# A change to a kernel

A Trainium2 kernel in raw Bass. Each change is traced through the code before it is run; then its result is given, and at the end why.

## The inputs

The reference program's inputs, by name, type and shape:

~~~text
x: float32 [12500, 32]
src: int32 [400000]
dst: int32 [400000]
edge_attr_16: float32 [400000, 16]
edge_attr_32: float32 [400000, 32]
L0_gnn_w1a: float32 [48, 96]
L0_gnn_b1a: float32 [96]
L0_gnn_w1b: float32 [96, 96]
L0_gnn_b1b: float32 [96]
L0_gnn_w2a: float32 [128, 48]
L0_gnn_b2a: float32 [48]
L0_gnn_w2b: float32 [48, 32]
L0_gnn_b2b: float32 [32]
L1_gnn_eps: float32 [1]
~~~

## The kernel

This version passes the check below. Parts that the changes do not touch are left out, as marked.

~~~python
from collections import namedtuple
from contextlib import ExitStack
import concourse.bass as bass
from concourse import mybir
P = 128
WINDOW = 48
WINDOW_SHARE_BITS = 16
WINDOW_SHARE = -(-(1 << WINDOW_SHARE_BITS) // WINDOW)
TILES = 5
CHUNK = TILES * P
SLOTS = 5
ROW_PAD = SLOTS
PIECE = 14
PITCH = 16
PIECE_SHARE_BITS = 16
PIECE_SHARE = -(-(1 << PIECE_SHARE_BITS) // PIECE)
PICK_SLOTS = (0, 1, 2, 3, 4)
LN_EPS = 1e-5
# ... lines 19 to 24 stand in the diff
Pick = namedtuple("Pick", "slot tile row place")
# ... lines 26 to 32 stand in the diff
Turn = namedtuple("Turn", "half offset")
def number(turn):
    return 2 * turn.half + turn.offset
def odd(turn):
    return turn.offset % 2
# ... lines 38 to 42 left out
def spread(ap, count, axis):
    shape = list(ap.shape)
    shape.insert(axis, count)
    return ap.unsqueeze(axis).broadcast_to(shape)
# ... lines 47 to 51 left out
def gnn_kernel(nc, x, src_cols, src_picks, dst_cols, dst_rows, edge16, edge32, w1a, b1a, w1b_t, b1b,
               w2a, b2a, w2b, b2b, eps, out):
    N, D = x.shape
    EDGE_ROWS = edge16.shape[1]
    D_EDGE = EDGE_ROWS // TILES
    PICK_ROW = P - D
    CHUNKS = edge16.shape[0]
    H1 = b1a.shape[0]
    H2 = b2a.shape[0]
    NP = 125
    BLOCKS = N // NP
    ITERS = CHUNKS // SLOTS
    SUMS = H1 + 1
    H2C = H2 + 1
    R_PAD = 64
    PSUM_COLS = 512
    LN_BLOCKS = 20
    LN_STEPS = BLOCKS // LN_BLOCKS
    GROUP = P // D
    GROUPS = BLOCKS // GROUP
# ... lines 72 to 74 left out
    BATCHES = BLOCKS // BATCH
    PAIRS = BATCH // 2
    AHEAD = 3
    PIECES = BLOCKS // PIECE
    HIGH_BITS = 12
    SUMMANDS = 2 * D + 2
# ... lines 81 to 87 stand in the diff
    assert NP * BLOCKS == N and ITERS * SLOTS == CHUNKS and LN_BLOCKS * LN_STEPS == BLOCKS
    assert TILES // 2 * D_EDGE == 32 and TILES % 2
    assert GROUP * GROUPS == BLOCKS and BATCH * BATCHES == BLOCKS and LN_BLOCKS % BATCH == 0
    assert (WINDOW - 1) * WINDOW_SHARE < 1 << WINDOW_SHARE_BITS and ITERS < P and H2C <= R_PAD and BATCH * H2C <= PSUM_COLS
    assert PIECES >= 3 and STEP_GROUPS == SLOTS and LN_STEPS >= 3 and PITCH <= WINDOW
    assert PITCH * D <= PSUM_COLS and EDGE_ROWS < PICK_ROW and PIECE <= PITCH == BLOCKS - (PIECES - 1) * PIECE
    assert all(block * PIECE_SHARE >> PIECE_SHARE_BITS == block // PIECE for block in range(BLOCKS))
    assert all(end % BATCH == 0 for end in LATE_ENDS) and LATE_ENDS[-1] == BLOCKS and PAIRS * NP <= PSUM_COLS and BATCHES % OUT_PARTS == 0 and BATCH * P <= PSUM_COLS
    projected_rows = nc.dram_tensor("projected_rows", [N, H1], F32, kind="Internal").ap()
    hidden_rows = nc.dram_tensor("hidden_rows", [N, D], F32, kind="Internal").ap()
    base_rows = nc.dram_tensor("base_rows", [ITERS, ROW_PAD], I32, kind="Internal").ap()
    base_line = nc.dram_tensor("base_line", [ITERS, SLOTS], F32, kind="Internal").ap()
    owner_rows = nc.dram_tensor("owner_rows", [ITERS, PICK_ROWS, P], F32, kind="Internal").ap()
    far_rows = nc.dram_tensor("far_rows", [ITERS, ROW_PAD], I32, kind="Internal").ap()
    with ExitStack() as ctx:
        def sb(name, shape, dt=F32, scope=None):
            return (scope or ctx).enter_context(nc.sbuf_tensor(name, shape, dt))
        def sem(name):
            return ctx.enter_context(nc.semaphore(name))
        nodes = sb("nodes", [P, BLOCKS, D])
        hidden = sb("hidden", [P, BLOCKS, D])
        part_high = sb("part_high", [P, BLOCKS * D], F32R)
        part_low = sb("part_low", [P, BLOCKS * D], F32R)
        stats = sb("stats", [P, 4, BLOCKS])
        sums = sb("sums", [P, SUM_COLS])
        w_edge = sb("w_edge", [P, TILES, H1])
# ... lines 114 to 123 left out
        window_i = sb("window_i", [P, WINDOW], I32)
        window_f = sb("window_f", [P, WINDOW])
        piece_i = sb("piece_i", [P, PIECES], I32)
        minus_piece = sb("minus_piece", [P, PIECES])
# ... lines 128 to 134 stand in the diff
        far_i = sb("far_i", [P, ROW_PAD], I32)
        far_n = sb("far_n", [P, ROW_PAD], I32)
        bases = sb("bases", [1, ITERS * ROW_PAD], I32)
        fars = sb("fars", [1, ITERS * ROW_PAD], I32)
# ... lines 139 to 143 left out
        places_now = sb("places_now", [P, 2, PICK_ROWS])
        def index(k, parity):
            return indices[:, parity, k, :]
        edges = sb("edges", [P, 2 * SLOTS, TILES * D])
        def slots_of(parity):
# ... lines 149 to 156 stand in the diff
        owner_in = sb("owner_in", [P, PICK_ROWS, P])
        wide_rows = [sb(f"wide_rows{s}", [P, P]) for s in range(WIDES)]
        banks = ctx.enter_context(nc.psum_tensor("banks", [P, 8 * PSUM_COLS], F32))
        bank = [banks[:, k * PSUM_COLS:(k + 1) * PSUM_COLS] for k in range(8)]
# ... lines 161 to 178 left out
        owners_in = [[sem("owners_in0")], [sem(f"owners_in1_{parity}") for parity in range(2)]]
        x_view = x.rearrange("(p b) f -> p b f", b=BLOCKS)
        out_view = out.rearrange("(p b) f -> p b f", b=BLOCKS)
        projected_view = projected_rows.rearrange("(p b) f -> p b f", b=BLOCKS)
        hidden_view = hidden_rows.rearrange("(p b) f -> p b f", b=BLOCKS)
# ... lines 184 to 186 left out
        assert SCRATCH <= SUM_COLS
# ... lines 188 to 194 left out
        codes = whole.bitcast(F32).rearrange("p (i r) -> p i r", r=PICK_ROWS)
# ... lines 196 to 200 left out
        def rows_of_batch(picks, b):
            rows = [pick.row for pick in picks if pick.slot in BATCH_SLOTS[b]]
# ... lines 203 to 252 left out
        def segments(blocks):
            for j in range(PIECES):
                piece = piece_blocks(j)
                first, last = max(piece.start, blocks.start), min(piece.stop, blocks.stop)
# ... lines 257 to 270 left out
        def subtract_high(engine, blocks, high, p):
            for j, of_piece, of_step in segments(blocks):
                whole_blocks = slice(blocks.start + of_step.start, blocks.start + of_step.stop)
                last = engine.tensor_tensor(piece_of(part_low, j)[:, :, of_piece].rearrange("p f b -> p b f"),
                                            hidden[0:NP, whole_blocks, :], high[:, of_step, :], ALU.subtract)
            last.then_inc(p["split"], 1)
        def copy_high(blocks, high, p):
            for j, of_piece, of_step in segments(blocks):
                last = nc.scalar.copy(piece_of(part_high, j)[:, :, of_piece].rearrange("p f b -> p b f"),
                                      high[:, of_step, :])
            last.then_inc(p["high_copied"], 1)
# ... lines 282 to 293 left out
        def prepare(scope):
# ... lines 295 to 303 left out
            edge_weights_in = sem("edge_weights_in")
# ... lines 305 to 342 left out
            def copy_projected(copy, on, g, done):
# ... lines 344 to 346 left out
                copy(projected[0:NP, g % ROW_SLOTS, :, :],
                     bank[2 + g % 2][0:NP, 0:GROUP * H1].rearrange("p (j n) -> p j n", n=H1)).then_inc(done, 1)
            with nc.Block() as block:
                @block.sync
                def _(sp):
# ... lines 352 to 357 left out
                    for j in range(GROUP):
                        sp.dma_start(w_msg[j * D:(j + 1) * D, j, :], w1a[0:D, :]).then_inc(diagonals_in, 16)
# ... lines 360 to 362 left out
                    sp.dma_start(w1b_ext_t[0:H1, 0:H1], w1b_t).then_inc(mean_weights_in, 16)
                    sp.dma_start(w1b_ext_t[0:H1, H1:SUMS], b1b.unsqueeze(1)).then_inc(mean_weights_in, 16)
                    sp.dma_start(w2a_low[0:H1, :], w2a[D:D + H1, :]).then_inc(mean_weights_in, 16)
# ... lines 366 to 381 left out
                def _(act):
                    def copy_turned(g):
# ... lines 384 to 386 left out
                        nc.scalar.copy(hidden_t[:, g % 2, 0:NP], bank[g % 2][:, 0:NP]).then_inc(turned_copied, 1)
                    def copy_self(g):
                        act.wait_ge(self_products, g + 1)
                        nc.scalar.copy(self_part[0:NP, g * GROUP:(g + 1) * GROUP, :],
                                       bank[4 + g % 2][0:NP, 0:GROUP * H2].rearrange("p (j n) -> p j n", n=H2)
                                       ).then_inc(self_copied, 1)
                    act.dma_start(bias_all[:, :], b1a.partition_broadcast(P)).then_inc(bias_in, 16)
                    act.wait_ge(diagonals_clear, 4)
# ... lines 395 to 403 stand in the diff
                    for step in range(LEAD):
                        root(act, step, norm)
                    for step in range(LN_STEPS):
                        ahead = step + LEAD
                        for n, g in enumerate(groups_of(step)):
# ... lines 409 to 411 left out
                            if g and by_scalar(g - 1):
                                copy_projected(nc.scalar.copy, act, g - 1, moved_by_scalar)
# ... lines 414 to 419 left out
                            if g == TURN_CODES_AFTER:
                                act.wait_ge(codes_turned, 2)
                                nc.scalar.copy(owner_in[0:ITERS, 0:FIRST_CODES, :].rearrange("p r e -> p (r e)"),
                                               bank[6][0:ITERS, 0:FIRST_CODES * P]).then_inc(codes_copied, 1)
                                nc.scalar.copy(owner_in[0:ITERS, FIRST_CODES:PICK_ROWS, :].rearrange("p r e -> p (r e)"),
                                               bank[7][0:ITERS, 0:(PICK_ROWS - FIRST_CODES) * P]
# ... lines 426 to 430 left out
                    nc.scalar.copy(sums[:, 0:SCRATCH_EDGES], zero_col[:, 0:1].broadcast_to([P, SCRATCH_EDGES]))
                    act.wait_ge(edge_weights_in, 16 * N_EDGE_WEIGHTS)
                @block.gpsimd
                def _(pool):
# ... lines 435 to 437 left out
                    nc.gpsimd.memset(w_edge[:, :, :], 0.0).then_inc(diagonals_clear, 1)
# ... lines 439 to 443 left out
                    nc.gpsimd.iota(window_i[:, :], pattern=[[1, WINDOW]], base=0,
# ... lines 445 to 451 left out
                    nc.gpsimd.memset(w_mean[H1:SUMS, H2:H2C], 1.0).then_inc(tail_fills, 1)
                    pool.wait_ge(tail_fills, 1)
                    nc.gpsimd.memset(sums[:, SCRATCH:SUM_COLS], 0.0).then_inc(tail_fills, 1)
                    for k in range(SLOTS):
                        nc.gpsimd.memset(message[k][:, :, H1:SUMS], 1.0).then_inc(tail_fills, 1)
# ... lines 457 to 461 left out
                def _(pe):
# ... lines 463 to 471 left out
                    for g in range(GROUPS):
# ... lines 473 to 493 left out
                        if g == TURN_CODES_AFTER - 1:
                            pe.wait_ge(codes_ready, 1)
                            for pick in sorted(PICK_TABLE, key=lambda pick: pick.row):
# ... lines 497 to 499 left out
                                turn_codes = nc.tensor.transpose(to[0:ITERS, column:column + P],
                                                                 codes[:, :, pick.place], ident[:, :])
                                if pick.row in (FIRST_CODES - 1, PICK_ROWS - 1):
                                    turn_codes.then_inc(codes_turned, 1)
                @block.vector
                def _(dve):
                    def add_bias(to, of):
                        return nc.vector.tensor_tensor(to, of, spread(bias_all[0:NP, :], GROUP, 1), ALU.add)
                    def list_picks():
                        by_place = picked_source.rearrange("p (i r) -> p i r", r=PICK_ROWS)
# ... lines 510 to 512 left out
                        nc.vector.tensor_copy(by_place[:, :, SLOTS:PICK_ROWS],
                                              sources_by_iter[:, :, 1:4:2, TILES - 2]).then_inc(division, 1)
                    def divide():
                        dve.wait_ge(division, 2)
                        nc.vector.tensor_scalar(whole, picked_source, 1.0 / BLOCKS, 0.5 / BLOCKS - 0.5, ALU.mult,
                                                ALU.add).then_inc(division, 1)
                        dve.wait_ge(division, 3)
                        nc.vector.scalar_tensor_tensor(out=rest, in0=whole, scalar=float(-BLOCKS), in1=picked_source,
                                                       op0=ALU.mult, op1=ALU.add).then_inc(division, 1)
                    def correct():
                        dve.wait_ge(division, 4)
                        nc.vector.tensor_scalar(carry, rest, float(BLOCKS), None, ALU.is_ge).then_inc(division, 1)
                        dve.wait_ge(division, 5)
                        nc.vector.scalar_tensor_tensor(out=block_of, in0=carry, scalar=float(-BLOCKS), in1=rest,
# ... lines 527 to 541 left out
                                                       ).then_inc(codes_ready, 1)
                    def place():
                        nc.vector.scalar_tensor_tensor(out=places[:, :, :].rearrange("p i r -> p (i r)"),
                                                       in0=picked_source, scalar=float(-PIECE), in1=block_of,
                                                       op0=ALU.mult, op1=ALU.add).then_inc(places_ready, 1)
# ... lines 547 to 553 stand in the diff
                    for step in range(LEAD):
                        dve.wait_ge(x_in[step], ROWS_MOVED)
                        centre(dve, step, norm)
                    dve.wait_ge(bias_in, 16)
                    for step in range(LEAD):
# ... lines 559 to 588 left out
        def sum_near_windows(layer, scope):
            width, row, table = (SUMS, H1, projected_rows) if layer == 0 else (2 * D, D, hidden_rows)
            edge_in = sem(f"edge_in{layer}")
            gather_in = gathers_in[layer]
            multiplied = sem("multiplied") if layer == 0 else None
# ... lines 594 to 600 left out
            picks = LAYER_PICKS[layer]
            PICKS = [len(some) for some in picks]
            ROUND = sum(PICKS)
# ... lines 604 to 611 left out
            picks_copied = sem("picks_copied") if layer == 0 else None
# ... lines 613 to 622 left out
            if layer:
# ... lines 624 to 631 left out
                onehot_r = sb("onehot_r", [P, SLOTS, TILES, WINDOW], F32R, scope=scope)
            owner_hot = sb(f"owner_hot{layer}", [P, PIECES * PICKS[1] * P], F32R, scope=scope)
            hot_cols, placed_cols = SLOTS * TILES * WINDOW, 2 * PITCH * D
            if layer == 0:
# ... lines 636 to 638 left out
                onehots = flat[:, 0:hot_cols].rearrange("p (k t w) -> p k t w", k=SLOTS, w=WINDOW)
# ... lines 640 to 644 left out
            owner_homes = [owner_in] if layer == 0 else [owner_in, hidden[:, :, :].rearrange("p b f -> p (b f)")[
                :, placed_cols:placed_cols + PICK_ROWS * P].rearrange("p (r e) -> p r e", e=P)]
            def owners_of(turn):
                return owner_homes[odd(turn) if layer else 0]
            def wait_for_owners(act, turn):
                if layer == 0:
                    act.wait_ge(owners_in[0][0], 16 * number(turn) + 16)
                else:
                    act.wait_ge(owners_in[1][odd(turn)], 16 * (turn.half + turn.offset // 2) + 16)
            placed_halves = placed_flat.rearrange("p (s f b) -> p s f b", s=2, f=D)
            placed_rows = [placed_halves[:, half, :, :] for half in range(2)]
            def batch_hot(b, parity):
                first = PIECES * P * sum(pick.slot < BATCH_SLOTS[b][0] for pick in picks[1])
                rows = rows_of_batch(picks[parity], b)
                return owner_hot[0:NP, first:first + PIECES * P * (rows.stop - rows.start)]
            def pick_hot(pick, j, parity):
                b = BATCH_OF_SLOT[pick.slot]
                hots = batch_hot(b, parity).rearrange("p (j s e) -> p j s e", j=PIECES, e=P)
                return hots[:, j, pick.row - rows_of_batch(picks[parity], b).start, :]
# ... lines 664 to 670 stand in the diff
            window_banks = (3, 4)
            FRONT = TILES // 2
            FRONT_ROWS = FRONT * D_EDGE
            FRONT_HOMES = ((0, 1), (1, 2))
            LAST_HOMES = (0, 2)
            def parity_of(k, turn):
                return (odd(turn) + k) % 2
            def front_product(k, turn, half):
                return bank[FRONT_HOMES[parity_of(k, turn)][half]][:, 0:FRONT * H1]
            def both_fronts(k, turn):
                start = FRONT_HOMES[parity_of(k, turn)][0] * PSUM_COLS
# ... lines 682 to 687 stand in the diff
            def window_home(k, turn):
                return window_banks[parity_of(k, turn)]
            placed_home = [n % 2 for n in range(ROUND)]
            ramp = {home: bank[home][:, PSUM_COLS - WINDOW:PSUM_COLS] for home in window_banks}
# ... lines 692 to 694 left out
            def picks_of(k, turn):
                return [n for n, pick in enumerate(picks[odd(turn)]) if pick.slot == k]
            def tiles_in(k, parity):
                return TILES - sum(pick.slot == k for pick in picks[parity])
            def picks_before(turn):
                return before(turn, *PICKS)
            def place_in_round(n, turn):
                return n + (PICKS[0] if odd(turn) else 0)
            def out_blocks(part):
                return slice(part * BLOCKS // OUT_PARTS, (part + 1) * BLOCKS // OUT_PARTS)
            def picks_ahead(k, turn):
                if layer == 0:
                    return sum(pick.slot < k - 1 for pick in picks[odd(turn)]) - (k == 0)
                return sum(pick.slot < k for pick in picks[odd(turn)])
            def at(turn, k):
                return step_on(turn, k // SLOTS), k % SLOTS
            FIRST, BEFORE_LAST, LAST = Turn(0, 0), Turn(0, ITERS - 2), Turn(0, ITERS - 1)
            HALVES = (ITERS - 1) // 2
            with nc.Block(no_gpsimd_drain=True) as block:
                @block.sync
                def _(sp):
                    def exchange_bounds():
                        sp.wait_ge(bounds_ready, 2)
                        sp.dma_start(base_line, low[0:ITERS, :]).then_inc(bounds_out, 16)
                        sp.dma_start(base_rows, low_i[0:ITERS, :]).then_inc(bounds_out, 16)
                        sp.dma_start(far_rows, far_n[0:ITERS, :]).then_inc(bounds_out, 16)
                        sp.wait_ge(bounds_out, 48)
                        sp.dma_start(base_all[:, :], base_line.rearrange("i s -> (i s)").partition_broadcast(P)
                                     ).then_inc(bounds_in, 16)
                        sp.dma_start(bases[:, :], base_rows.rearrange("i s -> (i s)").unsqueeze(0)
                                     ).then_inc(bounds_in, 16)
# ... lines 726 to 732 stand in the diff
                                     edge32[0:SLOTS, :, :, :].rearrange("k p t d -> p k (t d)")).then_inc(edge_in, 16)
                    if layer == 0:
                        sp.wait_ge(owners_out, ROWS_MOVED)
                        load_owners(0, owner_in, owners_in[0][0])
# ... lines 737 to 739 left out
                    if layer == 0:
# ... lines 741 to 744 left out
                        for j in range(2):
                            sp.dma_start(w_out[j * R_PAD:j * R_PAD + H2, j, :], w2b).then_inc(late_weights_in, 16)
                            sp.dma_start(w_out[j * R_PAD + H2:j * R_PAD + H2C, j, :],
                                         b2b.unsqueeze(0)).then_inc(late_weights_in, 16)
                    if layer == 0:
                        with sp.Fori(0, ITERS - 1) as i:
                            sp.wait_ge(squares_up, NBATCHES * i + NBATCHES)
                            load_owners(i + 1, owner_in, owners_in[0][0])
                    else:
                        def load_second_next(turn):
                            i = number(turn)
                            sp.wait_ge(squares_up, NBATCHES * i + NBATCHES)
                            load_owners(i + 2, owners_of(turn), owners_in[1][odd(turn)])
# ... lines 758 to 760 left out
                        load_second_next(Turn(0, ITERS - 3))
# ... lines 762 to 768 left out
                def _(pool):
                    def gathers(k, turn, first=False):
                        i = number(turn)
                        pool.wait_ge(rectified, SLOTS * i + (k + 1))
                        if not first:
                            pool.wait_ge(indexed, i)
                            pool.wait_ge(pieces_summed, picks_before(turn) + (ROUND + picks_ahead(k, turn)))
                        pool.sem_inc(opened, 1)
                        for t in range(tiles_in(k, odd(turn))):
                            if t == tiles_in(k, odd(turn)) // 2 and not first:
                                pool.wait_ge(halves_summed, picks_before(turn) + (picks_ahead(k, turn) + 1))
                                pool.sem_inc(opened, 1)
                            pool.indirect_dma_start(
                                gathered_rows(k, row)[:, t, :], None, table,
                                bass.IndirectOffsetOnAxis(ap=index(k, odd(turn))[:, t:t + 1], axis=0)
# ... lines 784 to 791 left out
                def _(pe):
                    def sum_pieces(n, turn):
                        pick, home = picks[odd(turn)][n], place_in_round(n, turn)
                        pe.wait_ge(owners_hot[BATCH_OF_SLOT[pick.slot]], number(turn) + 1)
                        pe.wait_ge(pieces_placed, picks_before(turn) + (n + ROUND + 1 - since(pick_home, home)))
                        for m, (j, part) in enumerate(products_of_a_pick):
                            rows = piece_of(part, j)
                            last = nc.tensor.matmul(
                                bank[pick_home[home]][:, 0:PITCH * D].rearrange(
                                    "p (f b) -> p f b", b=PITCH)[:, :, 0:rows.shape[2]],
                                pick_hot(pick, j, odd(turn)), rows,
                                start=(m == 0), stop=(m == len(products_of_a_pick) - 1))
                            if m == len(products_of_a_pick) // 2 - 1:
                                last.then_inc(halves_summed, 1)
                        last.then_inc(pieces_summed, 1)
                    def turn_pick(n, turn):
                        pe.wait_ge(picked, picks_before(turn) + (n + ROUND + 1))
                        pe.wait_ge(picks_copied, picks_before(turn) + (n + ROUND))
                        nc.tensor.transpose(bank[7][:, 0:P], wide_rows[wide_home[place_in_round(n, turn)]][:, :],
                                            ident[:, :]).then_inc(picks_turned, 1)
                    def edge_products(k, turn):
                        i = number(turn)
                        pe.wait_ge(edge_in, 16 * i + 16)
                        pe.wait_ge(rectified, SLOTS * i + (k + SLOTS - 1))
                        pe.wait_ge(added, SLOTS * i + (k + SLOTS))
                        for half in range(2):
                            rows = slice(half * FRONT_ROWS, (half + 1) * FRONT_ROWS)
# ... lines 819 to 827 stand in the diff
                        pe.wait_ge(hot, SLOTS * i + (k + 1))
                        pe.wait_ge(summed, SLOTS * i + (k + SLOTS + 1 - len(window_banks)))
                        for t in range(TILES):
                            last = nc.tensor.matmul(bank[window_home(k, turn)][0:summands, 0:WINDOW],
                                                    summand(k, t), onehot[k][:, t, :],
                                                    start=(t == 0), stop=(t == TILES - 1))
                        last.then_inc(windows, 1)
                    def chunks(turn, first=False, last=False):
                        for k in range(SLOTS):
                            if not (last and k + LOOK >= SLOTS):
                                later, slot = at(turn, k + LOOK)
                                for n in picks_of(slot, later):
                                    sum_pieces(n, later)
                            if layer == 0 and not (last and k + 1 >= SLOTS):
                                later, slot = at(turn, k + 1)
# ... lines 843 to 853 stand in the diff
                    if layer == 0:
                        pe.sem_inc(multiplied, SLOTS)
                        pe.sem_inc(picks_turned, ROUND)
                        pe.wait_ge(mean_weights_in, 16 * N_MEAN_WEIGHTS)
                        nc.tensor.matmul(bank[window_banks[1]][0:SUMS, 0:H2], w1b_ext_t[0:H1, :], w2a_low[0:H1, :],
                                         start=True, stop=True).then_inc(w_mean_made, 1)
                    for k in range(LOOK):
                        for n in picks_of(k, FIRST):
                            sum_pieces(n, FIRST)
                    if layer == 0:
                        for k in range(2):
                            for n in picks_of(k, FIRST):
                                turn_pick(n, FIRST)
# ... lines 867 to 873 left out
                    chunks(LAST, last=True)
                    scatter(SLOTS - 1, LAST)
                    if layer:
                        pe.wait_ge(summed, SLOTS * ITERS + SLOTS)
                        for q in range(BATCHES):
                            if q >= len(bank):
                                pe.wait_ge(joined, q - len(bank) + 1)
                            for j in range(BATCH):
                                last = nc.tensor.transpose(bank[q % len(bank)][0:NP, j * P:(j + 1) * P],
                                                           sums[:, q * BATCH + j:N:BLOCKS], ident[:, :])
                            last.then_inc(turned, 1)
                @block.scalar
                def _(act):
                    def make_hots(b, turn):
                        i, past = number(turn), step_on(turn, -1)
                        used = [n for k in BATCH_SLOTS[b] for n in picks_of(k, past)]
                        wait_for_owners(act, turn)
                        act.wait_ge(pieces_summed, picks_before(past) + (ROUND + used[-1] + 1))
                        whole_batch = batch_hot(b, odd(turn))
                        hots = whole_batch.rearrange("p (j e) -> p j e", j=PIECES)
                        rows = owners_of(turn)[0:NP, rows_of_batch(picks[odd(turn)], b), :].rearrange("p r e -> p (r e)")
                        for j in range(PIECES):
                            last = nc.scalar.activation(hots[:, j, :], rows, ACT.Square,
                                                        bias=minus_piece[0:NP, j:j + 1], scale=1.0)
                        last.then_inc(squares_up, 1)
                        act.wait_ge(squares_up, NBATCHES * i + (b + 1))
                        nc.scalar.activation(whole_batch, whole_batch.bitcast(F32), ACT.Relu, bias=1.0,
# ... lines 901 to 909 stand in the diff
                        act.wait_ge(windows, SLOTS * i + (k + 1))
                        if layer:
                            act.wait_ge(rows_split, SLOTS * i + (k + 1))
                            nc.scalar.activation(message_parts[:, k, :, 0:2 * D], message[k][:, :, 0:2 * D],
                                                 ACT.Relu).then_inc(rectified, 1)
                        else:
# ... lines 916 to 929 stand in the diff
                            act.dma_start(edges[:, slots, :],
                                          edge32[bass.ds(SLOTS * i, SLOTS), :, :, :].rearrange("k p t d -> p k (t d)")
                                          ).then_inc(edge_in, 16)
                    def chunks(turn, last=False):
                        for k in range(SLOTS):
                            rectify(k, turn)
                            if k == 0 and not last:
                                load_edges(step_on(turn, 1))
                            if layer == 0 and not (last and k + 2 >= SLOTS):
                                later, slot = at(turn, k + 2)
                                for n in picks_of(slot, later):
                                    copy_pick(n, later)
                            if not last:
# ... lines 943 to 946 left out
                    if layer == 0:
                        act.sem_inc(picks_copied, ROUND)
# ... lines 949 to 951 left out
                        nc.scalar.copy(sums[:, SCRATCH_EDGES:SCRATCH_ROWS],
                                       zero_col[:, 0:1].broadcast_to([P, SCRATCH_ROWS - SCRATCH_EDGES])
                                       ).then_inc(cleared_low, 1)
                        for k in range(2):
                            for n in picks_of(k, FIRST):
# ... lines 957 to 965 left out
                    chunks(LAST, last=True)
                @block.vector
                def _(dve):
                    def find_extremes():
                        dve.wait_ge(rows_in, ROWS_MOVED * SLOTS)
                        nc.vector.tensor_reduce(low[0:ITERS, :], by_iter[0:ITERS, :, :], AX.X, ALU.min
                                                ).then_inc(extremes, 1)
                        nc.vector.tensor_reduce(high[0:ITERS, :], by_iter[0:ITERS, :, :], AX.X, ALU.max
                                                ).then_inc(extremes, 1)
                        dve.wait_ge(extremes, 2)
                    def find_bounds():
# ... lines 977 to 979 left out
                        nc.vector.tensor_copy(low_i[0:ITERS, 0:SLOTS], low[0:ITERS, :]).then_inc(bounds_ready, 1)
# ... lines 981 to 989 left out
                    def find_offsets():
                        dve.wait_ge(bounds_in, 48)
                        dve.wait_ge(destinations_in, 16)
                        nc.vector.tensor_tensor(offsets, destinations[:, :, :],
                                                spread(base_all[:, :], TILES, 2), ALU.subtract).then_inc(offset_ready, 1)
# ... lines 995 to 1003 left out
                    def select(n, turn):
                        pick, place = picks[odd(turn)][n], place_in_round(n, turn)
                        placed = placed_rows[placed_home[place]]
                        done = picks_before(turn)
                        dve.wait_ge(pieces_summed, done + (n + ROUND + 1))
                        dve.wait_ge(picked, done + (n + ROUND + 1 - since(placed_home, place)))
                        dve.wait_ge(laid_out, 2 * number(turn) + 2)
# ... lines 1011 to 1015 left out
                        dve.wait_ge(pieces_placed, done + (n + ROUND + 1))
                        if layer == 0:
                            dve.wait_ge(picks_turned, done + (n + ROUND + 1 - since(wide_home, place)))
                            rows = wide_rows[wide_home[place]][:, PICK_ROW:P]
                        else:
                            dve.wait_ge(rectified, SLOTS * number(turn) + (pick.slot + 1))
                            rows = gathered_rows(pick.slot, row)[:, pick.tile, :]
                        nc.vector.tensor_reduce(rows, placed[:, :, :], AX.X, ALU.add).then_inc(picked, 1)
                    def mark(k, turn):
# ... lines 1025 to 1027 left out
                        nc.vector.tensor_tensor(
                            onehot[k][:, :, :], spread(ramp[window_home(k, turn)], TILES, 1),
                            spread(offsets_now[:, odd(turn), k, :], WINDOW, 2), ALU.is_equal).then_inc(hot, 1)
                    def add_edges(k, turn):
                        i, counts = number(turn), [16 * tiles_in(k, parity) for parity in range(2)]
                        dve.wait_ge(gather_in[k], before(turn, *counts) + counts[odd(turn)])
                        if layer == 0:
                            dve.wait_ge(multiplied, SLOTS * i + (k + SLOTS + 1))
                            other = both_fronts(k, turn)
                            rows = gathered_rows(k, row)[:, 0:2 * FRONT, :].rearrange("p (s t) n -> p s (t n)", s=2)
                        else:
                            dve.wait_ge(edge_in, 16 * i + 16)
                            dve.wait_ge(picked, picks_before(turn) + (picks_of(k, turn)[-1] + ROUND + 1))
# ... lines 1041 to 1064 left out
                    def lay_out(turn):
                        i, parity = number(turn), odd(turn)
# ... lines 1067 to 1071 left out
                    def next_indices(turn):
                        nc.vector.tensor_copy(indices[:, odd(turn), :, :],
                                              sources[:, bass.ds(SLOTS * number(turn), SLOTS), :]).then_inc(indexed, 1)
                    def chunks(turn, first=False, last=False):
# ... lines 1076 to 1078 left out
                        for k in range(SLOTS):
                            earlier, slot = at(turn, k - 2)
# ... lines 1081 to 1088 left out
                            if not (last and k + SELECT >= SLOTS):
                                later, slot = at(turn, k + SELECT)
# ... lines 1091 to 1096 left out
                    dve.sem_inc(pieces_placed, ROUND)
                    dve.sem_inc(picked, ROUND)
# ... lines 1099 to 1106 left out
                    if layer == 0:
                        dve.wait_ge(w_mean_made, 1)
                        nc.vector.tensor_copy(w_mean[0:SUMS, 0:H2], bank[window_banks[1]][0:SUMS, 0:H2]
# ... lines 1110 to 1112 left out
                    for k in range(SELECT):
                        for n in picks_of(k, FIRST):
# ... lines 1115 to 1124 left out
                    chunks(LAST, last=True)
                    for k in (SLOTS - 2, SLOTS - 1):
                        add_window(k, LAST, window_base(k, LAST))
                    dve.wait_ge(summed, SLOTS * ITERS + SLOTS)
                    def join(q, half, done):
                        b = slice(q * BATCH, (q + 1) * BATCH)
                        turned_rows = bank[q % len(bank)][0:NP, 0:BATCH * P].rearrange("p (b n) -> p b n", n=P)
# ... lines 1132 to 1138 left out
                            if q:
                                dve.wait_ge(joined_high, q)
                                join(q - 1, 1, joined)
        def sum_far_windows(layer):
# ... lines 1143 to 1150 stand in the diff
                for s in used:
                    nc.sync.sem_clear(s)
                nc.all_engine_barrier()
            def chunk_messages(i, k):
                chunk = SLOTS * i + k
                with nc.Block() as block:
                    @block.sync
                    def _(sp):
                        sp.dma_start(index(0, 0), src_cols[:, bass.ds(chunk, 1), :].rearrange("p o t -> p (o t)")
                                     ).then_inc(staged, 16)
                        if layer == 0:
                            sp.dma_start(edge_t(0, 0)[0:EDGE_ROWS, :], edge16[bass.ds(chunk, 1), :, :].rearrange(
# ... lines 1163 to 1167 left out
                    def _(pool):
                        pool.wait_ge(staged, 16)
                        for t in range(TILES):
                            pool.indirect_dma_start(
                                gathered_rows(0, row)[:, t, :], None, table,
# ... lines 1173 to 1175 left out
                    def _(pe):
                        if layer == 0:
                            pe.wait_ge(edge_in, 16)
                            nc.tensor.matmul(bank[0][:, 0:TILES * H1], edge_t(0, 0)[0:EDGE_ROWS, :],
                                             w_edge[0:EDGE_ROWS, :, :].rearrange("p t n -> p (t n)"),
                                             start=True, stop=True).then_inc(multiplied, 1)
                    @block.scalar
                    def _(act):
                        act.wait_ge(added, 1)
                        nc.scalar.activation(message[0][:, :, 0:row], gathered_rows(0, row), ACT.Relu)
                    @block.vector
                    def _(dve):
                        nc.vector.tensor_copy(far_offset[:, :], offsets[:, bass.ds(chunk, 1), :].rearrange(
                            "p o t -> p (o t)"))
                        dve.wait_ge(gather_in[k], 16 * TILES * i + (gathers_done[k] + 16 * TILES))
                        if layer == 0:
                            dve.wait_ge(multiplied, 1)
                            other = bank[0][:, 0:TILES * H1].rearrange("p (t n) -> p t n", n=H1)
# ... lines 1194 to 1199 left out
            def add_window(base, w):
                with nc.Block() as block:
                    @block.vector
                    def _(dve):
# ... lines 1204 to 1206 left out
                        nc.vector.tensor_tensor(far_onehot, spread(window_f[:, :], TILES, 1),
                                                spread(far_offset[:, :], WINDOW, 2), ALU.is_equal).then_inc(hot, 1)
# ... lines 1209 to 1214 left out
                    def _(pe):
                        pe.wait_ge(hot, 1)
                        for t in range(TILES):
                            last = nc.tensor.matmul(bank[3][0:width, 0:WINDOW], message[0][:, t, 0:width],
                                                    far_onehot[:, t, :], start=(t == 0), stop=(t == TILES - 1))
                        last.then_inc(window, 1)
                clear(moved, hot, window)
            some = nc.values_load(far_flag[0:1, 0:1], min_val=0, max_val=N)
            with nc.If(some > 0):
                with nc.Fori(0, ITERS) as i:
                    for k in range(SLOTS):
                        chunk_messages(i, k)
                        base = nc.values_load(bases[0:1, bass.ds(ROW_PAD * i + k, 1)], min_val=0, max_val=N - 1)
                        last = nc.values_load(fars[0:1, bass.ds(ROW_PAD * i + k, 1)], min_val=0,
# ... lines 1229 to 1238 left out
        def update_nodes(scope):
# ... lines 1240 to 1269 left out
            TURN, OUTPUT = AHEAD, AHEAD + 2
            def blocks(q):
                return slice(q * BATCH, (q + 1) * BATCH)
            with nc.Block(no_gpsimd_drain=True) as block:
                @block.tensor
                def _(pe):
                    def mean(q):
                        if q >= AHEAD:
                            pe.wait_ge(scaled, q - AHEAD + 1)
                        for j in range(BATCH):
                            last = nc.tensor.matmul(bank[q % AHEAD][0:NP, j * P:(j + 1) * P],
                                                    sums[0:SUMS, q * BATCH + j:N:BLOCKS], w_mean[0:SUMS, :],
                                                    start=True, stop=True)
                        last.then_inc(means, 1)
                    def turn(q):
# ... lines 1285 to 1289 left out
                        for j in range(PAIRS):
                            last = nc.tensor.transpose(
# ... lines 1292 to 1294 left out
                        last.then_inc(turned, 1)
# ... lines 1296 to 1298 left out
                    for q in range(BATCHES):
# ... lines 1300 to 1304 left out
                        for j in range(PAIRS):
                            last = nc.tensor.matmul(bank[OUTPUT + q % 2][0:NP, j * P:(j + 1) * P],
# ... lines 1307 to 1309 left out
                        last.then_inc(outputs, 1)
# ... lines 1311 to 1313 left out
                def _(act):
                    def rectify(q):
                        act.wait_ge(shifted, q + 1)
                        nc.scalar.activation(update[0:NP, q % AHEAD, :, 0:H2], update[0:NP, q % AHEAD, :, 0:H2],
                                             ACT.Relu).then_inc(updates, 1)
# ... lines 1319 to 1349 left out
                def _(dve):
                    def first_layer(q):
# ... lines 1352 to 1361 left out
                        nc.vector.tensor_tensor(update[0:NP, s, :, 0:H2], view[:, :, 0:H2],
                                                spread(inverse[0:NP, 1, :], H2, 2), ALU.mult).then_inc(scaled, 1)
# ... lines 1364 to 1457 left out
~~~

## The check

Each version is built for the chip and then run in the instruction-level simulator with its race detector on. The run must end, and the outputs must be finite and agree with the reference within bounds. A version can fail by a data race, a semaphore race, a deadlock, NaN or inf, wrong values, a read of memory that it has not written, or a refusal by the build. The simulator fills memory that was never written with NaN and refuses most reads of bytes that still belong to an earlier tile.

## Change 1, to the kernel above

~~~diff
--- before.py
+++ after.py
@@ -19,6 +19,7 @@
 F32 = mybir.dt.float32
 F32R = mybir.dt.float32r
 I32 = mybir.dt.int32
+F16 = mybir.dt.float16
 ALU = mybir.AluOpType
 ACT = mybir.ActivationFunctionType
 AX = mybir.AxisListType
@@ -26,7 +27,8 @@
 PICK_TABLE = (Pick(0, 4, 1, 0), Pick(1, 4, 2, 1), Pick(1, 3, 0, 5), Pick(2, 4, 3, 2), Pick(3, 4, 4, 3),
               Pick(3, 3, 5, 6), Pick(4, 4, 6, 4))
 PICK_ROWS = len(PICK_TABLE)
-LAYER_PICKS = ((tuple(pick for pick in PICK_TABLE if pick.tile == TILES - 1),) * 2,
+LAYER_PICKS = ((tuple(pick for pick in PICK_TABLE if pick.tile == TILES - 1),
+                tuple(pick for pick in PICK_TABLE if pick.tile == TILES - 1 or pick.slot == 1)),
                (PICK_TABLE, PICK_TABLE))
 BATCH_SLOTS = ((0, 1), (2, 3), (4,))
 BATCH_OF_SLOT = (0, 0, 1, 1, 2)
@@ -81,7 +83,7 @@
     OUT_PARTS = 5
     LATE_ENDS = (20, 40, 60, 80, 92, 100)
     PLACES = ITERS * PICK_ROWS
-    SUM_COLS = max(N + 2 * WINDOW, P * BLOCKS)
+    SUM_COLS = N + 2 * WINDOW
     WIDES = 3
     SPLIT_ROWS = (slice(0, 112), slice(112, NP))
     assert ITERS == NP and 2 * D <= SUMS
@@ -128,7 +130,7 @@
         sources = sb("sources", [P, CHUNKS, TILES], I32)
         destinations = sb("destinations", [P, CHUNKS, TILES], I32)
         offsets = destinations[:, :, :].bitcast(F32)
-        places = sb("places", [P, ITERS, PICK_ROWS])
+        places = sb("places", [P, ITERS, PICK_ROWS], F16)
         low = sb("low", [P, SLOTS])
         high = sb("high", [P, SLOTS])
         low_i = sb("low_i", [P, ROW_PAD], I32)
@@ -149,8 +151,11 @@
             return slice(parity * SLOTS, (parity + 1) * SLOTS)
         def edge_r(k, parity):
             return edges[:, parity * SLOTS + k, :].rearrange("p (t d) -> p t d", d=D)
+        edges_flat = edges[:, :, :].rearrange("p s c -> p (s c)")
+        edges_t = edges_flat[:, 0:2 * SLOTS * P].rearrange("p (s e) -> p s e", e=P)
+        second_t = edges_flat[:, 2 * SLOTS * P:(2 * SLOTS + 1) * P]
         def edge_t(k, parity):
-            return edges[:, parity * SLOTS + k, 0:P]
+            return edges_t[:, parity * SLOTS + k, :]
         gathered = [sb(f"gathered{k}", [P, TILES, H1]) for k in range(SLOTS)]
         messages = sb("messages", [P, SLOTS * TILES, SUMS])
         message = [messages[:, k * TILES:(k + 1) * TILES, :] for k in range(SLOTS)]
@@ -395,9 +400,10 @@
                     for t in range(TILES):
                         act.dma_start(w_edge[t * D_EDGE:(t + 1) * D_EDGE, t, :], w1a[D:D + D_EDGE, :]
                                       ).then_inc(edge_weights_in, 16)
-                    act.dma_start(w_edge[EDGE_ROWS:EDGE_ROWS + 1, TILES - 1, :], b1a.unsqueeze(0)
+                    act.dma_start(w_edge[EDGE_ROWS:EDGE_ROWS + 1, TILES - 2:TILES, :], spread(b1a.unsqueeze(0), 2, 1)
                                   ).then_inc(edge_weights_in, 16)
-                    act.dma_start(w_edge[PICK_ROW:P, TILES - 1, :], w1a[0:D, :]).then_inc(edge_weights_in, 16)
+                    act.dma_start(w_edge[PICK_ROW:P, TILES - 2:TILES, :], spread(w1a[0:D, :], 2, 1)
+                                  ).then_inc(edge_weights_in, 16)
                     act.wait_ge(ln_eps_ready, 1)
                     for step in range(LEAD):
                         square(act, squares[step % 2], step, norm)
@@ -547,7 +553,9 @@
                     nc.vector.memset(ln_eps[:, :], LN_EPS).then_inc(ln_eps_ready, 1)
                     nc.vector.memset(one_row[:, :], 1.0).then_inc(ones_ready, 1)
                     nc.vector.memset(zero_col[:, :], 0.0)
-                    nc.vector.memset(edges[64:PICK_ROW, :, 0:P], 1.0)
+                    nc.vector.memset(edges_t[64:PICK_ROW, :, :], 1.0)
+                    nc.vector.memset(second_t[0:64, :], 0.0)
+                    nc.vector.memset(second_t[64:PICK_ROW, :], 1.0)
                     dve.wait_ge(counted, 2)
                     nc.vector.tensor_copy(window_f[:, :], window_i[:, :])
                     nc.vector.tensor_scalar(minus_piece[:, :], piece_i[:, :], -1.0, None, ALU.mult)
@@ -664,7 +672,7 @@
             if layer == 0:
                 LOOK, SELECT = 3, 3
                 pick_home = [5 + n % 2 for n in range(ROUND)]
-                wide_home = [0, 1, 2, 0, 1] * 2
+                wide_home = [0, 1, 2, 0, 1, 0, 1, 2, 0, 1, 2]
             else:
                 LOOK, SELECT = 2, 1
                 pick_home = [0, 1, 2, 5, 6, 7, 0, 1, 2, 5, 6, 7, 2, 5]
@@ -682,6 +690,13 @@
                 return banks[:, start:start + 2 * PSUM_COLS].rearrange("p (s c) -> p s c", s=2)[:, :, 0:FRONT * H1]
             def last_product(k, turn):
                 return bank[LAST_HOMES[parity_of(k, turn)]][:, FRONT * H1:(FRONT + 1) * H1]
+            def picked_product(pick, turn):
+                if pick.tile == TILES - 1:
+                    return last_product(pick.slot, turn)
+                return front_product(pick.slot, turn, pick.tile // FRONT)[
+                    :, pick.tile % FRONT * H1:(pick.tile % FRONT + 1) * H1]
+            def picked_rows_t(pick, turn):
+                return edge_t(pick.slot, odd(turn)) if pick.tile == TILES - 1 else second_t
             summands = width if layer == 0 else SUMMANDS
             def summand(k, t):
                 return message[k][:, t, 0:width] if layer == 0 else message_parts[:, k, t, :]
@@ -726,7 +741,7 @@
                         sp.dma_start(fars[:, :], far_rows.rearrange("i s -> (i s)").unsqueeze(0)
                                      ).then_inc(bounds_in, 16)
                     if layer == 0:
-                        sp.dma_start(edges[0:EDGE_ROWS, slots_of(0), 0:P],
+                        sp.dma_start(edges_t[0:EDGE_ROWS, slots_of(0), :],
                                      edge16[0:SLOTS, :, :].rearrange("k d e -> d k e")).then_inc(edge_in, 16)
                     else:
                         sp.dma_start(edges[:, slots_of(0), :],
@@ -819,9 +834,14 @@
                             nc.tensor.matmul(front_product(k, turn, half), edge_t(k, odd(turn))[rows, :],
                                              w_edge[rows, half * FRONT:(half + 1) * FRONT, :].rearrange(
                                                  "p t n -> p (t n)"), start=True, stop=True)
-                        pe.wait_ge(picks_copied, picks_before(turn) + (picks_of(k, turn)[0] + ROUND + 1))
-                        nc.tensor.matmul(last_product(k, turn), edge_t(k, odd(turn)), w_edge[:, TILES - 1, :],
-                                         start=True, stop=True).then_inc(multiplied, 1)
+                        used = picks_of(k, turn)
+                        for n in used:
+                            pick = picks[odd(turn)][n]
+                            pe.wait_ge(picks_copied, picks_before(turn) + (n + ROUND + 1))
+                            last = nc.tensor.matmul(picked_product(pick, turn), picked_rows_t(pick, turn),
+                                                    w_edge[:, pick.tile, :], start=(pick.tile == TILES - 1),
+                                                    stop=True, skip_group_check=(pick.tile != TILES - 1))
+                        last.then_inc(multiplied, 1)
                     def scatter(k, turn):
                         i = number(turn)
                         pe.wait_ge(rectified, SLOTS * i + (k + SLOTS + 1))
@@ -843,11 +863,15 @@
                                 edge_products(slot, later)
                             if layer == 0 and not (last and k + 2 >= SLOTS):
                                 later, slot = at(turn, k + 2)
-                                for n in picks_of(slot, later):
+                                for n in picks_of(slot, later)[0:1]:
                                     turn_pick(n, later)
                             if not (first and k == 0):
                                 earlier, slot = at(turn, k - 1)
                                 scatter(slot, earlier)
+                            if layer == 0 and not (last and k + 2 >= SLOTS):
+                                later, slot = at(turn, k + 2)
+                                for n in picks_of(slot, later)[1:]:
+                                    turn_pick(n, later)
                     pe.sem_inc(windows, SLOTS)
                     pe.wait_ge(ramps_ready, (layer + 1) * len(ramp))
                     pe.sem_inc(pieces_summed, ROUND)
@@ -901,9 +925,9 @@
                                              scale=-1.0).then_inc(owners_hot[b], 1)
                     def copy_pick(n, turn):
                         act.wait_ge(picks_turned, picks_before(turn) + (n + ROUND + 1))
-                        slot = picks[odd(turn)][n].slot
-                        act.wait_ge(multiplied, SLOTS * number(turn) + (slot + 1))
-                        nc.scalar.copy(edge_t(slot, odd(turn))[PICK_ROW:P, :], bank[7][PICK_ROW:P, 0:P]
+                        pick = picks[odd(turn)][n]
+                        act.wait_ge(multiplied, SLOTS * number(turn) + (pick.slot + 1))
+                        nc.scalar.copy(picked_rows_t(pick, turn)[PICK_ROW:P], bank[7][PICK_ROW:P, 0:P]
                                        ).then_inc(picks_copied, 1)
                     def rectify(k, turn):
                         i = number(turn)
@@ -916,14 +940,16 @@
                             act.wait_ge(added, SLOTS * i + (k + SLOTS + 1))
                             tiles = tiles_in(k, odd(turn))
                             act.wait_ge(multiplied, SLOTS * i + (k + SLOTS + 1))
-                            nc.scalar.activation(message[k][:, TILES - 1, 0:row],
-                                                 last_product(k, turn), ACT.Relu)
+                            for n in picks_of(k, turn):
+                                pick = picks[odd(turn)][n]
+                                nc.scalar.activation(message[k][:, pick.tile, 0:row], picked_product(pick, turn),
+                                                     ACT.Relu)
                             nc.scalar.activation(message[k][:, 0:tiles, 0:row], gathered_rows(k, row)[:, 0:tiles, :],
                                                  ACT.Relu).then_inc(rectified, 1)
                     def load_edges(turn):
                         i, slots = number(turn), slots_of(odd(turn))
                         if layer == 0:
-                            act.dma_start(edges[0:EDGE_ROWS, slots, 0:P],
+                            act.dma_start(edges_t[0:EDGE_ROWS, slots, :],
                                           edge16[bass.ds(SLOTS * i, SLOTS), :, :].rearrange("k d e -> d k e")
                                           ).then_inc(edge_in, 16)
                         else:
@@ -1143,8 +1169,9 @@
             width, row, table = (SUMS, H1, projected_rows) if layer == 0 else (D, D, hidden_rows)
             staged, edge_in, multiplied = far_staged, far_edge_in, far_multiplied
             gather_in = gathers_in[0]
-            near = [TILES - sum(pick.slot == k for pick in LAYER_PICKS[0][0]) for k in range(SLOTS)]
-            gathers_done = [16 * ITERS * (near[k] + TILES * layer) for k in range(SLOTS)]
+            near = [[TILES - sum(pick.slot == k for pick in some) for some in LAYER_PICKS[0]] for k in range(SLOTS)]
+            gathers_done = [16 * ((ITERS + 1) // 2 * near[k][0] + ITERS // 2 * near[k][1] + ITERS * TILES * layer)
+                            for k in range(SLOTS)]
             far_onehot = messages[:, TILES:2 * TILES, 0:WINDOW]
             added, moved, hot, window = far_added, far_moved, far_hot, far_window
             def clear(*used):
~~~

### Trace

1. The diff, in order.
 - `F16` is named.
 - `LAYER_PICKS[0]`: the odd turns of layer 0 now also pick tile 3 of slot 1.
 - `SUM_COLS` loses its `P * BLOCKS` alternative.
 - `places` becomes fp16.
 - `edge_t` becomes a dense view of `edges`, and `second_t` is a new 128-column piece behind it.
 - `w_edge` gets bias and `w1a` rows in tiles 3 and 4.
 - The memsets of `edges` follow the new views.
 - `wide_home` gets 11 entries.
 - `picked_product` and `picked_rows_t` choose the product's bank and its stationary rows.
 - Loads go to `edges_t`.
 - `edge_products` runs one matmul per pick, tile 3 accumulating into a front product.
 - The second `turn_pick` moves behind `scatter`.
 - `copy_pick` writes `picked_rows_t`.
 - `rectify` reads `picked_product`.
 - `load_edges` follows, and `gathers_done` counts the two parities apart.

2. Picks. The layer 0 even turn has n = 0..4, one per slot. The odd turn filters the table in order: (0,4), (1,4), (1,3), (2,4), (3,4), (4,4), so n = 0..5 and `ROUND` = 11. `wide_home` has 5 + 6 = 11 entries, one per place, each half starting at 0. `pick_home` and `placed_home` are built from `range(ROUND)`. The lengths agree.

3. Views of `edges`. `TILES // 2 * D_EDGE == 32` gives D_EDGE = 16 and EDGE_ROWS = 80. `EDGE_ROWS < PICK_ROW` gives D < 48. `GROUP * GROUPS == BLOCKS`, `PITCH * D <= 512` and the memset on 64 to PICK_ROW fit D = 32, PICK_ROW = 96. `edges` then holds 10 x 160 = 1600 columns. `edges_t` takes 0..1279 and `second_t` 1280..1407. Both lie inside and do not overlap.

4. Does `second_t` hold written and correct rows? Rows 0:64 are set to 0, rows 64:96 to 1, and rows 96:128 come from `copy_pick` before the matmul, by `pe.wait_ge(picks_copied, ...)`. Against `w_edge[:, 3, :]`: rows 64..79 carry weights only for tile 4, so tile 3 is zero there from the memset; row 80 is b1a, 81..95 are zero, 96..127 are `w1a`. The product is the bias plus the picked row's share, and the front product supplies the edge part. The values are right.

5. Does accumulation survive the start flags? Chunk k = 1 of an odd turn has `parity_of` = (1+1)%2 = 0, so the front halves are in banks 0 and 1 and the last product in bank 0. Tile 3 is half 1, columns H1:2*H1 of bank 1. The tile 4 matmul with `start=True` clears bits of bank 0 only, as the Trainium skill's PSUM page limits a clear to the output's bank. The tile 3 matmul with `start=False` adds where the half 1 matmul set the bits. It closes.

6. Is `second_t` overwritten too early? `copy_pick` waits `multiplied` at `SLOTS * number(turn) + (pick.slot + 1)`. With the 5 initial counts that covers the same slot one turn back, and the previous use of `second_t` is two turns back. It closes.

7. Who now reads bank 1, and until when? Before, a front product was read only by the vector engine through `both_fronts`, and the last product by the scalar engine in banks 0 and 2. The new `rectify` line `nc.scalar.activation(message[k][:, pick.tile, 0:row], picked_product(pick, turn), ACT.Relu)` reads bank 1, columns H1:2*H1, for chunk 1 of an odd turn. Its gates include `added` at `SLOTS * i + (k + SLOTS + 1)` and `multiplied` at the same count.

8. What writes bank 1 next? Chunk 2 of that turn has parity (1+2)%2 = 1, and `FRONT_HOMES[1]` = (1, 2): front half 0 goes to bank 1, columns 0:2*H1. That overlaps the columns read in step 7. Is it held until `rectify(1)` has read? With turn number i = 1, k = 2, the waits are:
 - `rectified` at 5 + (2+4) = 11. `scatter`'s wait for chunk c is c + 6, so 5 counts are initial and 11 means chunks 0..5 are rectified; chunk 5 is k = 0 of this turn.
 - `added` at 5 + (2+5) = 12, which means chunks 0..6 are added; chunk 6 is k = 1.
 - `edge_in` at 32, which concerns only loads.
 `rectify(1)` of this turn would bring `rectified` to 12. The matmul asks for 11.

9. Does another wait on the tensor queue carry that order? In step k = 1 of the odd turn the queue holds `sum_pieces` for slot 4, then `edge_products` for slot 2, then the turn of slot 3, then `scatter(0)`. `sum_pieces` for n = 5 waits `owners_hot[2]` for this turn and `pieces_placed` for place 8, the pick of slot 2. Its select was due three slots ahead of slot 2, in the previous turn. Neither depends on `rectify(1)`. `scatter(0)` stands behind and waits on nothing later than chunk 0.

10. Does `picks_copied` carry it? The scalar queue runs `rectify(0)`, then `copy_pick` of slot 2, then `rectify(1)`. The tensor engine waits for that copy only after both front matmuls are issued, and the copy precedes `rectify(1)`. The wait on `added` cannot help either: `rectify(1)` itself waits for that `added`, so the read comes after the event that releases the matmul.

11. Thus, once chunk 1's add completes, the scalar engine's read and the tensor engine's write of bank 1 are released by the same increment with no edge between them. The passing code was balanced here: the last product alternates between banks 0 and 2 and needs only chunk c-2 rectified, while bank 1 was finished with at `added` of c-1. The diff moves one scalar read into bank 1 and leaves `edge_products`' `rectified` wait unchanged. The Trainium skill's PSUM page also counts a TensorE write and a ScalarE read of one bank and quadrant at once as a collision. An extra wait on the scalar side before its read would only delay it, and the printed tensor waits do not include it.

12. Remaining places.
 - Odd turns gather three tiles in slot 1, while `add_edges` still adds over four. Gathered tile 3 then holds an earlier turn's finite rows, and `rectify` copies only `0:tiles`, so that sum is unused.
 - `gathers_done`: ITERS = 125 gives 63 even and 62 odd turns, as the formula counts.
 - The moved second turn waits for the first pick's copy, which follows `rectify(4)` of the even turn; its product was issued a step earlier, so no cycle shows.
 - Layer 0's `owner_hot` grows by 7 x 128 x 4 = 3584 bytes; `places` frees 1750 and `sums` 816. The net is about 1 KiB, and a total cannot be formed.
 - `places` in fp16 holds small block positions; its readers are left out.

13. Weighing. The order missing between `rectify(1)` and the half 0 front matmul of chunk 2 recurs in every odd turn of layer 0, and is first met at turn number 1, before any output exists. No printed line offers a different fault met earlier. The forecast is a data race on PSUM bank 1 between the scalar engine's read and the tensor engine's write.

Verdict before the run: it fails with a data race (chance of passing: 5 in 100).

### Result

The version failed with a data race.

~~~text
PsumBankConflict: PSUM bank conflict (core 0): Activation READ(banks) and the earlier PE WRITE(banks) both use PSUM bank 1, partitions 0-31, and nothing orders them: the earlier instruction is PE instruction #308 and engine Activation is only synchronized with PE instructions through #288.
Prior Instruction I-1526 :  PE Matmult wait:S[added0]>=R[PE_tmp_1523] out=[dt.float32@banks_set+512:[[4096, 128], [1, 192]]] in=[dt.float32@w_edge_set:[[480, 32], [1, 192]], dt.float32@edges_set+896:[[1600, 32], [1, 128]]] start_tensor_calc=True stop_tensor_calc=True tile_size=(32, 128) tile_position=(0, 0) 
Current Instruction I-2434 : ACT Activation out=[dt.float32@messages_set+776:[[2425, 128], [1, 96]]] in=[dt.float32@banks_set+608:[[4096, 128], [1, 96]], 0, 1, 0] func=ActivationFunctionType.Relu 
~~~

## Trying a fix

Steps 7 to 11 found it. The PE write at `banks` column 512, from `edges` column 896 = 7 * 128, is chunk 2's half 0; the Activation read at 608 is chunk 1's tile 3. The wait on `rectified` must cover chunk 1.

~~~diff
--- before.py
+++ after.py
@@ -828,5 +828,7 @@
                         i = number(turn)
                         pe.wait_ge(edge_in, 16 * i + 16)
-                        pe.wait_ge(rectified, SLOTS * i + (k + SLOTS - 1))
+                        earlier, before_k = at(turn, k - 1)
+                        front_read = len(picks_of(before_k, earlier)) > 1
+                        pe.wait_ge(rectified, SLOTS * i + (k + SLOTS - 1 + int(front_read)))
                         pe.wait_ge(added, SLOTS * i + (k + SLOTS))
                         for half in range(2):
~~~

After a chunk with two picks, the front matmul waits for that chunk's `rectified` count, so the read of bank 1 precedes the write, and through `multiplied` also the vector engine's next read. The new risk is a deadlock: `scatter(0)` now stands behind `rectify(1)`. It already stood behind `added` of chunk 1, and the copy for slot 2 needs only an earlier turn on the tensor queue. The left-out lines leave some doubt about a hidden second fault. Chance of passing: 86 in 100.

The patched version passed the check.

The run confirms that the longer wait removes the reported race without a deadlock; the patched version was not run on a chip. The patch cures the fault and keeps the added pick. It gives up the overlap of `rectify(1)` with both front matmuls of chunk 2, though half 1 writes bank 2. The forecast's "needs only an earlier turn" is false: `copy_pick` also waits for `multiplied` and stands behind `rectify(0)`.

## Why change 1 failed

A write to a PSUM bank has to be ordered after the earlier reads of that bank, in the same 32-partition quadrant, by another engine. Before the change, ScalarE read the products of `edge_products` only in banks 0 and 2, where a wait for chunk c-2 suffices.

The rule is the message's, and the Trainium skill's PSUM page agrees: a TensorE write and a ScalarE read of one bank and quadrant at once collide, so a chip can be harmed too when the two overlap in time. Here the write's columns 0 to 191 of bank 1 also cover the columns 96 to 191 that are read, so a write that lands first would give tile 3 of chunk 1 the product of chunk 2.

The trace in hindsight. Steps 7 to 11 decided it, and they hold.

Step 9's "Neither depends on `rectify(1)`" leaned on left-out lines, since the calls of `make_hots` are not printed; the reported lack of order supports it. Step 12's space remark stayed partial before the run; the patched version's pass shows that the build accepts the total. It also bears out step 5's closure, since tile 4 stays in bank 0 and tile 3 in bank 1.

To carry over. When a change gives a second engine a read of a rotating PSUM bank, check that the next writer of that bank is ordered after that reader's completion, by a wait on its count or by a chain of other waits. A wait for an event that merely releases the read does not give that order.
